# Splitting the window-landing semaphores, reordering the high-part splits, and interleaving the ScalarE and VectorE step schedules in the gated convolution pair

A Trainium2 kernel in raw Bass, reviewed for correctness before it was run.

## The reference

~~~python
import numpy as np
import jax
import jax.numpy as jnp
def _softmax(x, axis=-1):
    return jax.nn.softmax(x, axis=axis)
def _gelu(x):
    return jax.nn.gelu(x, approximate=True)
def _silu(x):
    return jax.nn.silu(x)
def _sigmoid(x):
    return jax.nn.sigmoid(x)
def _layernorm(x, axis=-1, eps=1e-05):
    m = jnp.mean(x, axis=axis, keepdims=True)
    v = jnp.var(x, axis=axis, keepdims=True)
    return (x - m) / jnp.sqrt(v + eps)
def _scatter_add(tgt, idx, src, axis=0):
    return tgt.at[idx].add(src)
def _segment_sum(src, seg, n):
    return jax.ops.segment_sum(src, seg, n)
kernel_name = 'mk_conv_seq_d1_conv_nchw256_r4_849ad8'
def setup_inputs(seed: int=0):
    np.random.seed(seed)
    _w = jnp.asarray
    def _rec_inputs():
        import jax
        import jax.numpy as jnp
        _gk = jax.random.key(seed)
        x = -0.0003957 + 1 * jax.random.normal(jax.random.fold_in(_gk, 1), (16, 64, 56, 56), jnp.float32)
        return x
    x = _rec_inputs()
    def _L0_conv_setup():
        import jax, jax.numpy as jnp
        import numpy as np
        EPS = 1e-05
        CG_GROUPS = 4
        CG_ALPHA = 2.0
        def conv3x3(x, w, stride=1):
            return jax.lax.conv_general_dilated(x, w, window_strides=(stride, stride), padding=((1, 1), (1, 1)), dimension_numbers=('NCHW', 'OIHW', 'NCHW'))
        def qconv_cg(x, w, theta):
            cin = x.shape[1]
            base = cin // CG_GROUPS
            yp = conv3x3(x[:, :base], w[:, :base])
            yr = conv3x3(x[:, base:], w[:, base:])
            d = jax.nn.sigmoid(CG_ALPHA * (yp - theta[None, :, None, None]))
            return yp + d * yr
        def bn(x, gamma, beta, mean, var):
            inv = gamma * jax.lax.rsqrt(var + EPS)
            return x * inv[None, :, None, None] + (beta - mean * inv)[None, :, None, None]
        key = jax.random.key(seed)
        k0, k1, k2 = jax.random.split(key, 3)
        C = 64
        x = jax.random.normal(k0, (16, C, 56, 56), jnp.float32)
        scale = 1.0 / np.sqrt(C * 9)
        w_a = jax.random.normal(k1, (C, C, 3, 3), jnp.float32) * scale
        w_b = jax.random.normal(k2, (C, C, 3, 3), jnp.float32) * scale
        z = jnp.zeros((C,), jnp.float32)
        o = jnp.ones((C,), jnp.float32)
        return dict(x=x, w_a=w_a, theta_a=z, gamma_a=o, beta_a=z, mean_a=z, var_a=o, w_b=w_b, theta_b=z, gamma_b=o, beta_b=z, mean_b=z, var_b=o)
    _L0_conv_all = _L0_conv_setup()
    _L0_conv_in = {k: v for k, v in _L0_conv_all.items() if k in ('w_a', 'theta_a', 'gamma_a', 'beta_a', 'mean_a', 'var_a', 'w_b', 'theta_b', 'gamma_b', 'beta_b', 'mean_b', 'var_b')}
    del _L0_conv_all
    return {'x': x, 'L0_conv_w_a': _L0_conv_in['w_a'], 'L0_conv_theta_a': _L0_conv_in['theta_a'], 'L0_conv_gamma_a': _L0_conv_in['gamma_a'], 'L0_conv_beta_a': _L0_conv_in['beta_a'], 'L0_conv_mean_a': _L0_conv_in['mean_a'], 'L0_conv_var_a': _L0_conv_in['var_a'], 'L0_conv_w_b': _L0_conv_in['w_b'], 'L0_conv_theta_b': _L0_conv_in['theta_b'], 'L0_conv_gamma_b': _L0_conv_in['gamma_b'], 'L0_conv_beta_b': _L0_conv_in['beta_b'], 'L0_conv_mean_b': _L0_conv_in['mean_b'], 'L0_conv_var_b': _L0_conv_in['var_b']}
def reference(x, L0_conv_w_a, L0_conv_theta_a, L0_conv_gamma_a, L0_conv_beta_a, L0_conv_mean_a, L0_conv_var_a, L0_conv_w_b, L0_conv_theta_b, L0_conv_gamma_b, L0_conv_beta_b, L0_conv_mean_b, L0_conv_var_b):
    import jax
    import jax.numpy as jnp
    def _L0_conv_ref(x, w_a, theta_a, gamma_a, beta_a, mean_a, var_a, w_b, theta_b, gamma_b, beta_b, mean_b, var_b):
        import jax, jax.numpy as jnp
        import numpy as np
        EPS = 1e-05
        CG_GROUPS = 4
        CG_ALPHA = 2.0
        def conv3x3(x, w, stride=1):
            return jax.lax.conv_general_dilated(x, w, window_strides=(stride, stride), padding=((1, 1), (1, 1)), dimension_numbers=('NCHW', 'OIHW', 'NCHW'))
        def qconv_cg(x, w, theta):
            cin = x.shape[1]
            base = cin // CG_GROUPS
            yp = conv3x3(x[:, :base], w[:, :base])
            yr = conv3x3(x[:, base:], w[:, base:])
            d = jax.nn.sigmoid(CG_ALPHA * (yp - theta[None, :, None, None]))
            return yp + d * yr
        def bn(x, gamma, beta, mean, var):
            inv = gamma * jax.lax.rsqrt(var + EPS)
            return x * inv[None, :, None, None] + (beta - mean * inv)[None, :, None, None]
        h = jax.nn.relu(bn(qconv_cg(x, w_a, theta_a), gamma_a, beta_a, mean_a, var_a))
        h = bn(qconv_cg(h, w_b, theta_b), gamma_b, beta_b, mean_b, var_b)
        return jax.nn.relu(x + h)
    def _gn(v, G=32, eps=1e-05):
        B_, C_, H_, W_ = v.shape
        g = v.reshape(B_, G, C_ // G, H_, W_)
        m = jnp.mean(g, axis=(2, 3, 4), keepdims=True)
        s = jnp.var(g, axis=(2, 3, 4), keepdims=True)
        return ((g - m) / jnp.sqrt(s + eps)).reshape(v.shape)
    def _ln_c(v, eps=1e-06):
        m = jnp.mean(v, axis=1, keepdims=True)
        s = jnp.var(v, axis=1, keepdims=True)
        return (v - m) / jnp.sqrt(s + eps)
    def _ln_t(v, eps=1e-05):
        m = jnp.mean(v, axis=-1, keepdims=True)
        s = jnp.var(v, axis=-1, keepdims=True)
        return (v - m) / jnp.sqrt(s + eps)
    def _to_tokens(v):
        B_, C_, H_, W_ = v.shape
        return v.reshape(B_, C_, H_ * W_).transpose(0, 2, 1)
    def _from_tokens(t, like):
        B_, C_, H_, W_ = like.shape
        return t.transpose(0, 2, 1).reshape(B_, C_, H_, W_)
    x = _L0_conv_ref(x, L0_conv_w_a, L0_conv_theta_a, L0_conv_gamma_a, L0_conv_beta_a, L0_conv_mean_a, L0_conv_var_a, L0_conv_w_b, L0_conv_theta_b, L0_conv_gamma_b, L0_conv_beta_b, L0_conv_mean_b, L0_conv_var_b)
    return x
_drawn_inputs = setup_inputs
def setup_inputs(seed=0):
    import zlib
    import numpy as np
    out = dict(_drawn_inputs(seed))
    spreads = {'L0_conv_theta_a': (0.0, 0.428),
     'L0_conv_gamma_a': (1.0, 0.2),
     'L0_conv_beta_a': (0.0, 0.1),
     'L0_conv_mean_a': (0.0, 0.1),
     'L0_conv_var_a': (1.0, 0.2),
     'L0_conv_theta_b': (0.0, 0.352),
     'L0_conv_gamma_b': (1.0, 0.2),
     'L0_conv_beta_b': (0.0, 0.1),
     'L0_conv_mean_b': (0.0, 0.1),
     'L0_conv_var_b': (1.0, 0.2)}
    factors = {}
    for name, (base, spread) in spreads.items():
        noise = np.random.default_rng([zlib.crc32(name.encode()), seed]).standard_normal(out[name].shape)
        drawn = base * np.exp(spread * noise) if base else spread * noise
        out[name] = jnp.asarray(drawn.astype(out[name].dtype))
    for name, factor in factors.items():
        out[name] = (out[name] * factor).astype(out[name].dtype)
    return out
~~~

## The kernel before

This version passed the check below.

~~~python
from contextlib import ExitStack
import concourse.bass as bass
from concourse import mybir
ALU = mybir.AluOpType
ACT = mybir.ActivationFunctionType
F32 = mybir.dt.float32
F32R = mybir.dt.float32r
P = 128
EPS = 1e-5
ALPHA = 2.0
GROUPS = 4
TAPS = 3
RING = 4
BANK = 512
def gated_conv_pair_kernel(nc, x, w_a, theta_a, gamma_a, beta_a, mean_a, var_a,
                           w_b, theta_b, gamma_b, beta_b, mean_b, var_b, out):
    B, C, H, W = x.shape
    assert 2 * C == P and H % 8 == 0
    BASE = C // GROUPS
    MID = 2 * BASE
    SLOTS = H // 2
    HALF = SLOTS // 2
    BLK = HALF // 2
    N = BLK * W
    PADW = W + 2
    assert N <= BANK and 4 * MID == P and 8 * BASE == P
    with ExitStack() as ctx:
        def sb(name, shape, dt=F32):
            return ctx.enter_context(nc.sbuf_tensor(name, shape, dt))
        def sem(name):
            return ctx.enter_context(nc.semaphore(name))
        x_pair = sb("x_pair", [P, RING * SLOTS * W])
        h_pair = sb("h_pair", [P, SLOTS, W])
        win_mid = [sb(f"win_mid{k}", [P, SLOTS, W]) for k in range(2)]
        win_be = [sb(f"win_be{k}", [P, SLOTS, W]) for k in range(2)]
        mid_hi = [sb(f"mid_hi{k}", [P, SLOTS, PADW], F32R) for k in range(2)]
        mid_lo = [sb(f"mid_lo{k}", [P, SLOTS, PADW], F32R) for k in range(2)]
        base_hl = [sb(f"base_hl{k}", [P, SLOTS, PADW], F32R) for k in range(2)]
        last_lh = [sb(f"last_lh{k}", [P, SLOTS, PADW], F32R) for k in range(2)]
        base_hh = [sb(f"base_hh{k}", [P, SLOTS, PADW], F32R) for k in range(2)]
        last_hh = [sb(f"last_hh{k}", [P, SLOTS, PADW], F32R) for k in range(2)]
        gate = sb("gate", [P, 2, 2, N])
        gated = sb("gated", [P, 2, 2, N])
        mixed = sb("mixed", [P, 2, 2, N])
        rows_out = sb("rows_out", [P, HALF, 2, W])
        w_nat = [sb(f"w_nat{k}", [C, C, TAPS, TAPS]) for k in range(2)]
        SECTIONS = ((BASE, MID), (0, BASE), (C - BASE, BASE))
        w_pad = [[sb(f"w_pad{k}_{t}", [C, TAPS, TAPS + 2, n]) for t, (c0, n) in enumerate(SECTIONS)]
                 for k in range(2)]
        w_hi = [[sb(f"w_hi{k}_{t}", [P, TAPS, P], F32R) for t in range(3)] for k in range(2)]
        w_lo = [[sb(f"w_lo{k}_{t}", [P, TAPS, P], F32R) for t in range(3)] for k in range(2)]
        w_two = [[sb(f"w_two{k}_{t}", [P, P], F32R) for t in range(1, 3)] for k in range(2)]
        ident = sb("ident", [C, C])
        prm_rows = sb("prm_rows", [10, P])
        prm = sb("prm", [P, 2, 5])
        veps = sb("veps", [P, 2])
        rvar = sb("rvar", [P, 2])
        rstd0 = sb("rstd0", [P, 2])
        sq = sb("sq", [P, 2])
        corr = sb("corr", [P, 2])
        rstd = sb("rstd", [P, 2])
        inv = sb("inv", [P, 2])
        mi = sb("mi", [P, 2])
        shift = sb("shift", [P, 2])
        gate_bias = sb("gate_bias", [P, 2])
        psum = ctx.enter_context(nc.psum_tensor("acc", [P, 8, BANK], F32))
        w_landed = [sem(f"w_landed{c}") for c in "ab"]
        prm_landed = sem("prm_landed")
        ident_ready = sem("ident_ready")
        wpad_ready = sem("wpad_ready")
        wt_ready = sem("wt_ready")
        whi_ready = sem("whi_ready")
        wlo_ready = sem("wlo_ready")
        prmdup_ready = sem("prmdup_ready")
        prmT_ready = sem("prmT_ready")
        rvar_ready = sem("rvar_ready")
        rstd0_ready = sem("rstd0_ready")
        prm_chain = sem("prm_chain")
        consts_ready = sem("consts_ready")
        edges_zero = sem("edges_zero")
        x_landed = sem("x_landed")
        win_landed = [sem(f"win_landed{c}") for c in "ab"]
        hi_ready = [sem(f"hi_ready{c}") for c in "ab"]
        lo_ready = [sem(f"lo_ready{c}") for c in "ab"]
        hh_landed = [[sem(f"hh_landed{c}{g}") for g in range(2)] for c in "ab"]
        wtwo_ready = sem("wtwo_ready")
        yp_ready = [sem(f"yp_ready{c}") for c in "ab"]
        yr_ready = [sem(f"yr_ready{c}") for c in "ab"]
        gate_ready = [sem(f"gate_ready{c}") for c in "ab"]
        gated_ready = [sem(f"gated_ready{c}") for c in "ab"]
        mixed_ready = [sem(f"mixed_ready{c}") for c in "ab"]
        resid_ready = sem("resid_ready")
        h_ready = sem("h_ready")
        out_ready = sem("out_ready")
        out_stored = [sem(f"out_stored{g}") for g in range(2)]
        def halves(i, g):
            return 2 * i + g + 1
        SPLITS = 4
        def splits(i, g, n=SPLITS):
            return 2 * SPLITS * i + SPLITS * g + n
        WIN_DMAS = 4 + 8
        def windows(i):
            return 16 * WIN_DMAS * (i + 1)
        def x_at(i):
            start = (i % RING) * (SLOTS * W)
            return x_pair[:, bass.ds(start, SLOTS * W)]
        def weight_parts(t):
            U, L = slice(P // 2, P), slice(0, P // 2)
            return ((slice(0, P), slice(0, P)),) if t == 0 else ((L, L), (U, L))
        def half_slots(g):
            return slice(g * HALF, (g + 1) * HALF)
        def banks(g, kind):
            b = 4 * g + 2 * kind
            return psum[:, b:b + 2, 0:N]
        FIRST, LAST = 0, B + 1
        def steps(eng, body):
            body(0)
            body(1)
            with eng.Fori(2, B - 2) as i:
                body(i, True)
            for i in range(B - 2, B + 2):
                body(i)
        def on(i, inner, low, high):
            return inner or low <= i < high
        block = ctx.enter_context(nc.Block())
        @block.sync
        def _(sp):
            x_rows = x.rearrange("b c (s q) w -> b q c s w", q=2)
            out_rows = out.rearrange("b c (g s) w -> b g c (s w)", g=2)
            def load_x(i):
                for q in range(2):
                    dst = x_at(i)[q * C:(q + 1) * C, :].rearrange("c (s w) -> c s w", w=W)
                    src = x_rows[bass.ds(i, 1), q].rearrange("b c s w -> (b c) s w")
                    sp.dma_start(dst, src).then_inc(x_landed, 16)
            def load_windows(src, k):
                parts = [(win_mid[k], 0, MID, BASE), (win_be[k], 0, BASE, 0),
                         (win_be[k], P // 2, BASE, C - BASE)]
                for r in range(4):
                    q = (r + 1) % 2
                    off = (r - 1 - q) // 2
                    lo, hi = max(0, -off), min(SLOTS, SLOTS - off)
                    for dst, p0, n, c0 in parts:
                        sp.dma_start(dst[p0 + r * n:p0 + (r + 1) * n, lo:hi, :]
                                     .rearrange("c s w -> c (s w)"),
                                     src[q * C + c0:q * C + c0 + n,
                                         (lo + off) * W:(hi + off) * W]).then_inc(win_landed[k], 16)
            def store(i, g):
                sp.wait_ge(out_ready, 2 * halves(i, g))
                dst = out_rows[bass.ds(i, 1), g].rearrange("b c n -> (b c) n")
                sp.dma_start(dst, rows_out[g * C:(g + 1) * C].rearrange("c s q w -> c (s q w)")
                             ).then_inc(out_stored[g], 16)
            for k, w in enumerate((w_a, w_b)):
                sp.dma_start(w_nat[k][:].rearrange("o i a b -> o (i a b)"),
                             w.rearrange("o i a b -> o (i a b)")).then_inc(w_landed[k], 16)
                if k == 0:
                    load_x(0)
            h_flat = h_pair[:].rearrange("p s w -> p (s w)")
            sp.wait_ge(edges_zero, 1)
            sp.wait_ge(x_landed, 32)
            load_windows(x_at(0), 0)
            load_x(1)
            def body(i, inner=False):
                if on(i, inner, 0, B - 1):
                    sp.wait_ge(x_landed, 32 * (i + 2))
                    sp.wait_ge(lo_ready[0], splits(i, 1))
                    load_windows(x_at(i + 1), 0)
                if on(i, inner, 2, B + 2):
                    store(i - 2, 1)
                if on(i, inner, 0, B - 2):
                    if on(i, inner, 2, B):
                        sp.wait_ge(resid_ready, halves(i - 2, 1))
                    load_x(i + 2)
                if on(i, inner, 0, B):
                    sp.wait_ge(h_ready, halves(i, 1))
                    if on(i, inner, 1, B):
                        sp.wait_ge(lo_ready[1], splits(i - 1, 1))
                    load_windows(h_flat, 1)
                if on(i, inner, 1, B + 1):
                    store(i - 1, 0)
            steps(sp, body)
            for g in range(2):
                sp.wait_ge(out_stored[g], 16 * B)
        @block.gpsimd
        def _(pool):
            rows = [theta_a, gamma_a, beta_a, mean_a, var_a, theta_b, gamma_b, beta_b, mean_b, var_b]
            for n, v in enumerate(rows):
                pool.dma_start(prm_rows[n:n + 1, 0:C], v.rearrange("(a c) -> a c", a=1)
                               ).then_inc(prm_landed, 16)
            nc.gpsimd.memset(ident[:], 0.0).then_inc(ident_ready, 1)
            pool.wait_ge(ident_ready, 1)
            nc.gpsimd.affine_select(out=ident[:], in_=ident[:], compare_op=ALU.not_equal, fill=1.0,
                                    base=0, pattern=[[-1, C]], channel_multiplier=1
                                    ).then_inc(ident_ready, 1)
            def spread(k, i):
                flat_from = last_lh[k][P // 2:P].rearrange("p s w -> p (s w)").bitcast(F32)
                flat_to = last_hh[k][:].rearrange("p s w -> p (s w)").bitcast(F32)
                for g in range(2):
                    a, z = g * HALF * PADW, (g + 1) * HALF * PADW
                    pool.wait_ge(hi_ready[k], splits(i, g))
                    for half in range(2):
                        pool.dma_start(flat_to[half * (P // 2):(half + 1) * (P // 2), a:z - 1],
                                       flat_from[:, a + half:z - 1 + half]
                                       ).then_inc(hh_landed[k][g], 16)
            spread(0, 0)
            def body(i, inner=False):
                if on(i, inner, 1, B + 1):
                    spread(1, i - 1)
                if on(i, inner, 0, B - 1):
                    spread(0, i + 1)
            steps(pool, body)
        @block.tensor
        def _(pe):
            pe.wait_ge(ident_ready, 2)
            for k in range(2):
                for t, (c0, n) in enumerate(SECTIONS):
                    pe.wait_ge(wpad_ready, 2 * (3 * k + t + 1))
                    for dx in range(TAPS):
                        for q in range(2):
                            last = pe.transpose(
                                psum[0:4 * n, 3 * k + t, (2 * dx + q) * C:(2 * dx + q + 1) * C],
                                w_pad[k][t][:, dx, 1 - q:5 - q, :].rearrange("o r c -> o (r c)"),
                                ident[:])
                    last.then_inc(wt_ready, 1)
            pe.wait_ge(prmdup_ready, 1)
            pe.transpose(psum[:, 6, 0:10], prm_rows[:, :], ident[0:10, 0:10]).then_inc(prmT_ready, 1)
            pe.wait_ge(wtwo_ready, 8)
            pe.wait_ge(rvar_ready, 1)
            def conv(k, i, g):
                taps = range(TAPS)
                mid_h, mid_l, base, last = mid_hi[k], mid_lo[k], base_hl[k], last_lh[k]
                yp = [(base, w_hi[k][1][:, dx], dx) for dx in taps]
                yp += [(base, w_lo[k][1][:, 2], 2), (base_hh[k], w_two[k][0][:], 0)]
                yr = [(mid_h, w_hi[k][0][:, dx], dx) for dx in taps]
                yr += [(mid_h, w_lo[k][0][:, dx], dx) for dx in taps]
                yr += [(mid_l, w_hi[k][0][:, dx], dx) for dx in taps]
                yr += [(last, w_hi[k][2][:, dx], dx) for dx in taps]
                yr += [(last, w_lo[k][2][:, 2], 2), (last_hh[k], w_two[k][1][:], 0)]
                pe.wait_ge(lo_ready[k], splits(i, g))
                for kind, units, done in ((0, yp, yp_ready[k]), (1, yr, yr_ready[k])):
                    for u, (m, w, dx) in enumerate(units):
                        if m is last_hh[k]:
                            pe.wait_ge(hh_landed[k][g], 32 * (i + 1))
                        for b in range(2):
                            s0 = g * HALF + b * BLK
                            mm = pe.matmul(psum[:, 4 * g + 2 * kind + b, 0:N], w,
                                           m[:, s0:s0 + BLK, dx:dx + W],
                                           start=(u == 0), stop=(u == len(units) - 1))
                    mm.then_inc(done, 1)
            def body(i, inner=False):
                for g in range(2):
                    if on(i, inner, 0, B):
                        if on(i, inner, 2, B):
                            pe.wait_ge(mixed_ready[1], halves(i - 2, g))
                        conv(0, i, g)
                for g in range(2):
                    if on(i, inner, 1, B + 1):
                        if on(i, inner, 0, B):
                            pe.wait_ge(mixed_ready[0], halves(i, g))
                        else:
                            pe.wait_ge(mixed_ready[1], halves(i - 2, g))
                        conv(1, i - 1, g)
            steps(pe, body)
        @block.scalar
        def _(act):
            for n in range(6):
                act.wait_ge(wt_ready, n + 1)
                for dst, src in weight_parts(n % 3):
                    nc.scalar.activation(w_hi[n // 3][n % 3][dst].rearrange("p t m -> p (t m)"),
                                         psum[src, n, 0:TAPS * P], ACT.Copy).then_inc(whi_ready, 1)
            act.wait_ge(rvar_ready, 2)
            nc.scalar.activation(rstd0[:], rvar[:], ACT.Sqrt).then_inc(rstd0_ready, 1)
            def split_hi(k, i, g, inner):
                s = half_slots(g)
                if on(i, inner, 1, B):
                    act.wait_ge(yr_ready[k], halves(i - 1, g))
                if g == 0:
                    act.wait_ge(win_landed[k], windows(i))
                for dst, src in ((mid_hi[k][:], win_mid[k][:]),
                                 (base_hl[k][0:P // 2], win_be[k][0:P // 2]),
                                 (base_hh[k][0:P // 2], win_be[k][0:P // 2]),
                                 (last_lh[k][P // 2:P], win_be[k][P // 2:P])):
                    nc.scalar.activation(dst[:, s, 1:1 + W], src[:, s, :], ACT.Copy
                                         ).then_inc(hi_ready[k], 1)
            def open_gate(k, i, g):
                act.wait_ge(yp_ready[k], halves(i, g))
                nc.scalar.activation(gate[:, g], banks(g, 0), ACT.Sigmoid, scale=ALPHA,
                                     bias=gate_bias[:, k:k + 1]).then_inc(gate_ready[k], 1)
            def norm_h(i, g, inner):
                act.wait_ge(mixed_ready[0], halves(i, g))
                if on(i, inner, 1, B):
                    act.wait_ge(win_landed[1], windows(i - 1))
                nc.scalar.activation(h_pair[:, half_slots(g), :].rearrange("p (b s) w -> p b (s w)", b=2),
                                     mixed[:, g], ACT.Relu, scale=inv[:, 0:1],
                                     bias=shift[:, 0:1]).then_inc(h_ready, 1)
            def finish(i, g, inner):
                act.wait_ge(resid_ready, halves(i, g))
                if on(i, inner, 1, B):
                    act.wait_ge(out_stored[g], 16 * i)
                for q in range(2):
                    nc.scalar.activation(
                        rows_out[g * C:(g + 1) * C, :, q, :],
                        gated[q * C:(q + 1) * C, g].rearrange("c b (s w) -> c (b s) w", w=W),
                        ACT.Relu, bias=shift[q * C:(q + 1) * C, 1:2]).then_inc(out_ready, 1)
            act.wait_ge(edges_zero, 1)
            split_hi(0, 0, 0, False)
            split_hi(0, 0, 1, False)
            act.wait_ge(consts_ready, 1)
            def body(i, inner=False):
                if on(i, inner, 0, B):
                    open_gate(0, i, 0)
                if on(i, inner, 2, B + 2):
                    finish(i - 2, 1, inner)
                for g in range(2):
                    if on(i, inner, 1, B + 1):
                        split_hi(1, i - 1, g, inner)
                if on(i, inner, 0, B):
                    norm_h(i, 0, inner)
                    open_gate(0, i, 1)
                    norm_h(i, 1, inner)
                if on(i, inner, 1, B + 1):
                    open_gate(1, i - 1, 0)
                for g in range(2):
                    if on(i, inner, 0, B - 1):
                        split_hi(0, i + 1, g, inner)
                if on(i, inner, 1, B + 1):
                    open_gate(1, i - 1, 1)
                    finish(i - 1, 0, inner)
            steps(act, body)
        @block.vector
        def _(dve):
            for k in range(2):
                for t in (win_mid[k], win_be[k]):
                    for s in (0, SLOTS - 1):
                        nc.vector.memset(t[:, s, :], 0.0)
                for t in (mid_hi[k], mid_lo[k], base_hl[k], last_lh[k], base_hh[k]):
                    last = nc.vector.memset(t[:, :, 0:PADW:PADW - 1].bitcast(F32), 0.0)
            last.then_inc(edges_zero, 1)
            for k in range(2):
                dve.wait_ge(w_landed[k], 16)
                for t, (c0, n) in enumerate(SECTIONS):
                    nc.vector.memset(w_pad[k][t][:, :, 0:5:4, :], 0.0).then_inc(wpad_ready, 1)
                    nc.vector.tensor_copy(w_pad[k][t][:, :, 1:4, :],
                                          w_nat[k][:, c0:c0 + n].rearrange("o i a b -> o b a i")
                                          ).then_inc(wpad_ready, 1)
            dve.wait_ge(prm_landed, 160)
            nc.vector.tensor_copy(prm_rows[:, C:P], prm_rows[:, 0:C]).then_inc(prmdup_ready, 1)
            chain = [0]
            def link(ins):
                chain[0] += 1
                ins.then_inc(prm_chain, 1)
                dve.wait_ge(prm_chain, chain[0])
            dve.wait_ge(prmT_ready, 1)
            nc.vector.tensor_copy(prm[:].rearrange("p k n -> p (k n)"), psum[:, 6, 0:10]
                                  ).then_inc(rvar_ready, 1)
            dve.wait_ge(rvar_ready, 1)
            theta, gamma, beta, mean, var = (prm[:, :, n] for n in range(5))
            link(nc.vector.tensor_scalar(veps[:], var, EPS, None, ALU.add))
            nc.vector.reciprocal(rvar[:], veps[:]).then_inc(rvar_ready, 1)
            made = 0
            for n in range(6):
                made += len(weight_parts(n % 3))
                dve.wait_ge(whi_ready, made)
                for dst, src in weight_parts(n % 3):
                    hi = w_hi[n // 3][n % 3][dst].rearrange("p t m -> p (t m)")
                    nc.vector.tensor_tensor(w_lo[n // 3][n % 3][dst].rearrange("p t m -> p (t m)"),
                                            psum[src, n, 0:TAPS * P], hi.bitcast(F32), ALU.subtract
                                            ).then_inc(wlo_ready, 1)
            dve.wait_ge(wlo_ready, made)
            for k in range(2):
                for t in range(1, 3):
                    for h in range(2):
                        part = slice(h * (P // 2), (h + 1) * (P // 2))
                        nc.vector.tensor_copy(w_two[k][t - 1][part], w_lo[k][t][part, h].bitcast(F32)
                                              ).then_inc(wtwo_ready, 1)
            dve.wait_ge(rstd0_ready, 1)
            link(nc.vector.tensor_tensor(sq[:], rstd0[:], rstd0[:], ALU.mult))
            link(nc.vector.tensor_tensor(corr[:], sq[:], veps[:], ALU.mult))
            link(nc.vector.tensor_scalar(corr[:], corr[:], -0.5, 1.5, ALU.mult, ALU.add))
            link(nc.vector.tensor_tensor(rstd[:], rstd0[:], corr[:], ALU.mult))
            link(nc.vector.tensor_tensor(inv[:], gamma, rstd[:], ALU.mult))
            link(nc.vector.tensor_tensor(mi[:], mean, inv[:], ALU.mult))
            link(nc.vector.tensor_tensor(shift[:], beta, mi[:], ALU.subtract))
            nc.vector.tensor_scalar(gate_bias[:], theta, -ALPHA, None, ALU.mult
                                    ).then_inc(consts_ready, 1)
            def split_lo(k, i, g):
                s = half_slots(g)
                mid, be = win_mid[k], win_be[k]
                U, L = slice(P // 2, P), slice(0, P // 2)
                for n, (dst, src, hi) in ((1, (mid_lo[k][:], mid[:], mid_hi[k][:])),
                                          (2, (base_hl[k][U], be[L], base_hl[k][L])),
                                          (4, (last_lh[k][L], be[U], last_lh[k][U]))):
                    dve.wait_ge(hi_ready[k], splits(i, g, n))
                    nc.vector.tensor_tensor(dst[:, s, 1:1 + W], src[:, s, :],
                                            hi[:, s, 1:1 + W].bitcast(F32), ALU.subtract
                                            ).then_inc(lo_ready[k], 1)
                nc.vector.tensor_copy(base_hh[k][U, s, 0:W], be[L, s, :]).then_inc(lo_ready[k], 1)
            def mix(k, i, g, inner):
                dve.wait_ge(gate_ready[k], halves(i, g))
                dve.wait_ge(yr_ready[k], halves(i, g))
                if k == 0:
                    if on(i, inner, 2, B):
                        dve.wait_ge(out_ready, 2 * halves(i - 2, g))
                else:
                    if on(i, False, B - 1, B) and not inner:
                        dve.wait_ge(out_ready, 2 * halves(i - 1, g))
                nc.vector.tensor_tensor(gated[:, g], gate[:, g], banks(g, 1), ALU.mult
                                        ).then_inc(gated_ready[k], 1)
                dve.wait_ge(gated_ready[k], halves(i, g))
                if k == 1:
                    dve.wait_ge(h_ready, halves(i + 1, g) if (inner or i + 1 < B) else 2 * B)
                nc.vector.tensor_tensor(mixed[:, g], gated[:, g], banks(g, 0), ALU.add
                                        ).then_inc(mixed_ready[k], 1)
                if k == 1:
                    dve.wait_ge(mixed_ready[1], halves(i, g))
                    xs = x_at(i).rearrange("p (g b n) -> p g b n", g=2, b=2)[:, g]
                    nc.vector.scalar_tensor_tensor(gated[:, g], mixed[:, g], inv[:, 1:2], xs,
                                                   ALU.mult, ALU.add).then_inc(resid_ready, 1)
            dve.wait_ge(edges_zero, 1)
            for g in range(2):
                split_lo(0, 0, g)
            def body(i, inner=False):
                if on(i, inner, 2, B + 2):
                    mix(1, i - 2, 1, inner)
                for g in range(2):
                    if on(i, inner, 1, B + 1):
                        split_lo(1, i - 1, g)
                for g in range(2):
                    if on(i, inner, 0, B):
                        mix(0, i, g, inner)
                for g in range(2):
                    if on(i, inner, 0, B - 1):
                        split_lo(0, i + 1, g)
                if on(i, inner, 1, B + 1):
                    mix(1, i - 1, 0, inner)
            steps(dve, body)
_PARAMS = [f"L0_conv_{n}_{c}" for c in "ab" for n in ("w", "theta", "gamma", "beta", "mean", "var")]
_INS = ["x"] + _PARAMS
def kernel(**inputs):
    import numpy as _np
    import concourse.bacc as _bacc
    from concourse import mybir as _mybir
    from concourse.bass_utils import run_bass_kernel_spmd as _run
    nc = _bacc.Bacc("TRN2", target_bir_lowering=False, num_devices=1)
    arrays, args = {}, []
    for name in _INS:
        a = _np.ascontiguousarray(inputs[name])
        arrays[f"in_{name}_dram"] = a
        args.append(nc.dram_tensor(f"in_{name}_dram", a.shape, _mybir.dt.from_np(a.dtype), kind="ExternalInput").ap())
    shape = inputs["x"].shape
    args.append(nc.dram_tensor("out_0_dram", shape, _mybir.dt.from_np(_np.dtype("float32")), kind="ExternalOutput").ap())
    gated_conv_pair_kernel(nc, *args)
    r = _run(nc, [arrays], core_ids=[0])
    return r.results[0]["out_0_dram"]
~~~

## The change

The change lets each engine start on a half image as soon as the pieces it needs exist. Window DMAs now signal `mid_landed` and `be_landed` separately, the `last_lh` high part is produced before the `base_hh` copy, and that copy is deferred behind gate and normalisation work. ScalarE and VectorE interleave the two convolutions by half so that TensorE waits less. Consumers that relied on an indirect ordering now wait on `hi_ready` directly.

~~~diff
--- before.py
+++ after.py
@@ -78,9 +78,10 @@
         prm_chain = sem("prm_chain")
         consts_ready = sem("consts_ready")
         edges_zero = sem("edges_zero")
         x_landed = sem("x_landed")
-        win_landed = [sem(f"win_landed{c}") for c in "ab"]
+        mid_landed = [sem(f"mid_landed{c}") for c in "ab"]
+        be_landed = [sem(f"be_landed{c}") for c in "ab"]
         hi_ready = [sem(f"hi_ready{c}") for c in "ab"]
         lo_ready = [sem(f"lo_ready{c}") for c in "ab"]
         hh_landed = [[sem(f"hh_landed{c}{g}") for g in range(2)] for c in "ab"]
         wtwo_ready = sem("wtwo_ready")
@@ -97,11 +98,10 @@
             return 2 * i + g + 1
         SPLITS = 4
         def splits(i, g, n=SPLITS):
             return 2 * SPLITS * i + SPLITS * g + n
-        WIN_DMAS = 4 + 8
-        def windows(i):
-            return 16 * WIN_DMAS * (i + 1)
+        def windows(i, dmas):
+            return 16 * dmas * (i + 1)
         def x_at(i):
             start = (i % RING) * (SLOTS * W)
             return x_pair[:, bass.ds(start, SLOTS * W)]
         def weight_parts(t):
@@ -132,19 +132,19 @@
                     dst = x_at(i)[q * C:(q + 1) * C, :].rearrange("c (s w) -> c s w", w=W)
                     src = x_rows[bass.ds(i, 1), q].rearrange("b c s w -> (b c) s w")
                     sp.dma_start(dst, src).then_inc(x_landed, 16)
             def load_windows(src, k):
-                parts = [(win_mid[k], 0, MID, BASE), (win_be[k], 0, BASE, 0),
-                         (win_be[k], P // 2, BASE, C - BASE)]
-                for r in range(4):
-                    q = (r + 1) % 2
-                    off = (r - 1 - q) // 2
-                    lo, hi = max(0, -off), min(SLOTS, SLOTS - off)
-                    for dst, p0, n, c0 in parts:
+                for dst, p0, n, c0, landed in ((win_mid[k], 0, MID, BASE, mid_landed[k]),
+                                               (win_be[k], 0, BASE, 0, be_landed[k]),
+                                               (win_be[k], P // 2, BASE, C - BASE, be_landed[k])):
+                    for r in range(4):
+                        q = (r + 1) % 2
+                        off = (r - 1 - q) // 2
+                        lo, hi = max(0, -off), min(SLOTS, SLOTS - off)
                         sp.dma_start(dst[p0 + r * n:p0 + (r + 1) * n, lo:hi, :]
                                      .rearrange("c s w -> c (s w)"),
                                      src[q * C + c0:q * C + c0 + n,
-                                         (lo + off) * W:(hi + off) * W]).then_inc(win_landed[k], 16)
+                                         (lo + off) * W:(hi + off) * W]).then_inc(landed, 16)
             def store(i, g):
                 sp.wait_ge(out_ready, 2 * halves(i, g))
                 dst = out_rows[bass.ds(i, 1), g].rearrange("b c n -> (b c) n")
                 sp.dma_start(dst, rows_out[g * C:(g + 1) * C].rearrange("c s q w -> c (s q w)")
@@ -161,8 +161,9 @@
             load_x(1)
             def body(i, inner=False):
                 if on(i, inner, 0, B - 1):
                     sp.wait_ge(x_landed, 32 * (i + 2))
+                    sp.wait_ge(hi_ready[0], splits(i, 1))
                     sp.wait_ge(lo_ready[0], splits(i, 1))
                     load_windows(x_at(i + 1), 0)
                 if on(i, inner, 2, B + 2):
                     store(i - 2, 1)
@@ -172,8 +173,9 @@
                     load_x(i + 2)
                 if on(i, inner, 0, B):
                     sp.wait_ge(h_ready, halves(i, 1))
                     if on(i, inner, 1, B):
+                        sp.wait_ge(hi_ready[1], splits(i - 1, 1))
                         sp.wait_ge(lo_ready[1], splits(i - 1, 1))
                     load_windows(h_flat, 1)
                 if on(i, inner, 1, B + 1):
                     store(i - 1, 0)
@@ -195,9 +197,9 @@
                 flat_from = last_lh[k][P // 2:P].rearrange("p s w -> p (s w)").bitcast(F32)
                 flat_to = last_hh[k][:].rearrange("p s w -> p (s w)").bitcast(F32)
                 for g in range(2):
                     a, z = g * HALF * PADW, (g + 1) * HALF * PADW
-                    pool.wait_ge(hi_ready[k], splits(i, g))
+                    pool.wait_ge(hi_ready[k], splits(i, g, 3))
                     for half in range(2):
                         pool.dma_start(flat_to[half * (P // 2):(half + 1) * (P // 2), a:z - 1],
                                        flat_from[:, a + half:z - 1 + half]
                                        ).then_inc(hh_landed[k][g], 16)
@@ -234,8 +236,9 @@
                 yr += [(mid_h, w_lo[k][0][:, dx], dx) for dx in taps]
                 yr += [(mid_l, w_hi[k][0][:, dx], dx) for dx in taps]
                 yr += [(last, w_hi[k][2][:, dx], dx) for dx in taps]
                 yr += [(last, w_lo[k][2][:, 2], 2), (last_hh[k], w_two[k][1][:], 0)]
+                pe.wait_ge(hi_ready[k], splits(i, g))
                 pe.wait_ge(lo_ready[k], splits(i, g))
                 for kind, units, done in ((0, yp, yp_ready[k]), (1, yr, yr_ready[k])):
                     for u, (m, w, dx) in enumerate(units):
                         if m is last_hh[k]:
@@ -268,18 +271,20 @@
                     nc.scalar.activation(w_hi[n // 3][n % 3][dst].rearrange("p t m -> p (t m)"),
                                          psum[src, n, 0:TAPS * P], ACT.Copy).then_inc(whi_ready, 1)
             act.wait_ge(rvar_ready, 2)
             nc.scalar.activation(rstd0[:], rvar[:], ACT.Sqrt).then_inc(rstd0_ready, 1)
-            def split_hi(k, i, g, inner):
+            def split_hi(k, i, g, inner, parts=range(SPLITS)):
                 s = half_slots(g)
-                if on(i, inner, 1, B):
+                U, L = slice(P // 2, P), slice(0, P // 2)
+                if 0 in parts and on(i, inner, 1, B):
                     act.wait_ge(yr_ready[k], halves(i - 1, g))
-                if g == 0:
-                    act.wait_ge(win_landed[k], windows(i))
-                for dst, src in ((mid_hi[k][:], win_mid[k][:]),
-                                 (base_hl[k][0:P // 2], win_be[k][0:P // 2]),
-                                 (base_hh[k][0:P // 2], win_be[k][0:P // 2]),
-                                 (last_lh[k][P // 2:P], win_be[k][P // 2:P])):
+                for n in parts:
+                    if g == 0 and n == 0:
+                        act.wait_ge(mid_landed[k], windows(i, 4))
+                    if g == 0 and n == 1:
+                        act.wait_ge(be_landed[k], windows(i, 8))
+                    dst, src = ((mid_hi[k][:], win_mid[k][:]), (base_hl[k][L], win_be[k][L]),
+                                (last_lh[k][U], win_be[k][U]), (base_hh[k][L], win_be[k][L]))[n]
                     nc.scalar.activation(dst[:, s, 1:1 + W], src[:, s, :], ACT.Copy
                                          ).then_inc(hi_ready[k], 1)
             def open_gate(k, i, g):
                 act.wait_ge(yp_ready[k], halves(i, g))
@@ -287,9 +292,10 @@
                                      bias=gate_bias[:, k:k + 1]).then_inc(gate_ready[k], 1)
             def norm_h(i, g, inner):
                 act.wait_ge(mixed_ready[0], halves(i, g))
                 if on(i, inner, 1, B):
-                    act.wait_ge(win_landed[1], windows(i - 1))
+                    act.wait_ge(mid_landed[1], windows(i - 1, 4))
+                    act.wait_ge(be_landed[1], windows(i - 1, 8))
                 nc.scalar.activation(h_pair[:, half_slots(g), :].rearrange("p (b s) w -> p b (s w)", b=2),
                                      mixed[:, g], ACT.Relu, scale=inv[:, 0:1],
                                      bias=shift[:, 0:1]).then_inc(h_ready, 1)
             def finish(i, g, inner):
@@ -305,27 +311,32 @@
             split_hi(0, 0, 0, False)
             split_hi(0, 0, 1, False)
             act.wait_ge(consts_ready, 1)
             def body(i, inner=False):
-                if on(i, inner, 0, B):
-                    open_gate(0, i, 0)
-                if on(i, inner, 2, B + 2):
-                    finish(i - 2, 1, inner)
+                a, b, after = on(i, inner, 0, B), on(i, inner, 1, B + 1), on(i, inner, 0, B - 1)
+                before = on(i, inner, 2, B + 2)
                 for g in range(2):
-                    if on(i, inner, 1, B + 1):
-                        split_hi(1, i - 1, g, inner)
-                if on(i, inner, 0, B):
-                    norm_h(i, 0, inner)
-                    open_gate(0, i, 1)
-                    norm_h(i, 1, inner)
-                if on(i, inner, 1, B + 1):
-                    open_gate(1, i - 1, 0)
+                    if b:
+                        split_hi(1, i - 1, g, inner, range(3))
+                    if a:
+                        open_gate(0, i, g)
+                    if g == 0 and before:
+                        finish(i - 2, 1, inner)
+                    if g == 1 and a:
+                        norm_h(i, 0, inner)
+                    if b:
+                        split_hi(1, i - 1, g, inner, [3])
                 for g in range(2):
-                    if on(i, inner, 0, B - 1):
-                        split_hi(0, i + 1, g, inner)
-                if on(i, inner, 1, B + 1):
-                    open_gate(1, i - 1, 1)
-                    finish(i - 1, 0, inner)
+                    if after:
+                        split_hi(0, i + 1, g, inner, range(3))
+                    if b:
+                        open_gate(1, i - 1, g)
+                    if g == 0 and a:
+                        norm_h(i, 1, inner)
+                    if g == 1 and b:
+                        finish(i - 1, 0, inner)
+                    if after:
+                        split_hi(0, i + 1, g, inner, [3])
             steps(act, body)
         @block.vector
         def _(dve):
             for k in range(2):
@@ -387,9 +398,9 @@
                 mid, be = win_mid[k], win_be[k]
                 U, L = slice(P // 2, P), slice(0, P // 2)
                 for n, (dst, src, hi) in ((1, (mid_lo[k][:], mid[:], mid_hi[k][:])),
                                           (2, (base_hl[k][U], be[L], base_hl[k][L])),
-                                          (4, (last_lh[k][L], be[U], last_lh[k][U]))):
+                                          (3, (last_lh[k][L], be[U], last_lh[k][U]))):
                     dve.wait_ge(hi_ready[k], splits(i, g, n))
                     nc.vector.tensor_tensor(dst[:, s, 1:1 + W], src[:, s, :],
                                             hi[:, s, 1:1 + W].bitcast(F32), ALU.subtract
                                             ).then_inc(lo_ready[k], 1)
@@ -418,21 +429,25 @@
             dve.wait_ge(edges_zero, 1)
             for g in range(2):
                 split_lo(0, 0, g)
             def body(i, inner=False):
+                a, b, after = on(i, inner, 0, B), on(i, inner, 1, B + 1), on(i, inner, 0, B - 1)
                 if on(i, inner, 2, B + 2):
                     mix(1, i - 2, 1, inner)
-                for g in range(2):
-                    if on(i, inner, 1, B + 1):
-                        split_lo(1, i - 1, g)
-                for g in range(2):
-                    if on(i, inner, 0, B):
-                        mix(0, i, g, inner)
-                for g in range(2):
-                    if on(i, inner, 0, B - 1):
-                        split_lo(0, i + 1, g)
-                if on(i, inner, 1, B + 1):
+                if b:
+                    split_lo(1, i - 1, 0)
+                if a:
+                    mix(0, i, 0, inner)
+                if b:
+                    split_lo(1, i - 1, 1)
+                if a:
+                    mix(0, i, 1, inner)
+                if after:
+                    split_lo(0, i + 1, 0)
+                if b:
                     mix(1, i - 1, 0, inner)
+                if after:
+                    split_lo(0, i + 1, 1)
             steps(dve, body)
 _PARAMS = [f"L0_conv_{n}_{c}" for c in "ab" for n in ("w", "theta", "gamma", "beta", "mean", "var")]
 _INS = ["x"] + _PARAMS
 def kernel(**inputs):
~~~

## The check

The check is the build for the chip, then a run in the instruction-level simulator with its race detector on. The run must end, and the outputs must be finite and agree with the reference within bounds. The ways it can end:

A. it passes
B. a data race: two accesses to the same memory (SBUF, PSUM or DRAM) that nothing orders, a PSUM bank conflict among them
C. a semaphore race: a wait that different increments can meet, or an increment or clear that is not ordered with a wait and can change what the wait sees
D. deadlock or hang: instructions wait on each other for ever, whether the build finds the cycle, the simulator stops, or the run times out
E. NaN or inf turns up in an output or on the way
F. wrong values: finite, but they differ from the reference by more than the check allows
G. a read of memory that was never written or still holds another tile's data, or an access out of bounds
H. the build refuses the kernel: no space, an operand or instruction that the hardware rules do not allow, or a check of the builder such as low-precision accumulation
I. the chip stops the program with an error

## The review, before the run

Sizes: B=16, SLOTS=28, HALF=14, N=392. `splits(i,g,n)` is 8i+4g+n.

**`hi_ready` under deferral (least trusted).** Part 3 is now issued later, so counts keep their meaning only if nothing of the same k overtakes it. In ScalarE `body`, each k runs g=0 parts 0–2, g=0 `[3]`, g=1 parts 0–2, g=1 `[3]`. Count n therefore still means parts 0..n-1.
- VectorE needs `mid_hi` (n=1), `base_hl` (n=2) and `last_lh` (now n=3). Part 2 is `last_lh`, so n=3 is right.
- GpSimd's `spread` reads only `last_lh[U]`, and `splits(i, g, 3)` covers it.
- `base_hh[L]` is part 3. `lo_ready` no longer implies it, but `conv` adds `pe.wait_ge(hi_ready[k], splits(i, g))`.
- Window reuse also needs part 3 finished, since it reads `win_be[L]`. Both `load_windows` calls now wait on `hi_ready` and `lo_ready` for (i,1) or (i-1,1).

**Overwriting split buffers.** Part 0 of each half waits `yr_ready[k]` at `halves(i-1,g)`. The later `[3]` call skips that wait, but follows it on ScalarE. VectorE and `spread` inherit the ordering through `hi_ready`. `last_lh[U]` is not rewritten while `spread` reads it, because TensorE waits `hh_landed` at 32(i+1) before raising `yr_ready`.

**DMA semaphores.** Per `load_windows`, `mid_landed` gets 4×16=64 and `be_landed` 8×16=128. The waits are `windows(i,4)`=64(i+1) and `windows(i,8)`=128(i+1). The next batch is issued only after all eight `hi_ready` steps of the previous image, which follow both waits. No partial sum of two batches can satisfy a wait. `norm_h` waits for both before rewriting `h_pair`.

**PSUM and shared tiles.** `conv(1,i-1,g)` waits `mixed_ready[0]` at `halves(i,g)` (in body 16, `mixed_ready[1]` at `halves(14,g)`), and `conv(0,i,g)` waits `mixed_ready[1]` at `halves(i-2,g)`. The unguarded case is `conv(0,1,g)`. It needs `lo_ready[0]` of (1,g), and in VectorE body 0 both `mix(0,0,*)` still precede `split_lo(0,1,*)`. For g=0, `hi_ready[0]`=12 also comes after `norm_h(0,1)`. `gate` is rewritten only after such a conv. `gated` is protected by `out_ready` at 2·halves(i-2,g) in `mix(0,i,g)`, and `mixed` by `h_ready` in `mix(1,i,g)` for i < B-1. Moving `finish(i-2,1)` keeps `out_ready` in order: (i-2,1) early in body i, (i-1,0) at its end.

**Deadlock, body i.**
- ScalarE first needs h windows i-1, issued in SP body i-1 from events of that body only.
- `open_gate(0,i,0)` needs `conv(0,i,0)`, whose inputs were completed in body i-1.
- `finish(i-2,1)` needs `mix(1,i-2,1)`, first in VectorE's body.
- `norm_h(i,0)` needs `mix(0,i,0)`, which sits behind only `split_lo(1,i-1,0)` and the preceding mix. Those need ScalarE work already issued.
- `split_lo(1,i-1,1)` needs ScalarE parts issued before `norm_h(i,0)`.
- `split_hi(0,i+1,0)` needs x windows i+1, issued at the start of SP body i from body i-1 splits.
- `open_gate(1,i-1,0)` needs `conv(1,i-1,0)`, with `hi_ready[1]`, `lo_ready[1]` and `mixed_ready[0]` all raised by earlier work.
- `mix(1,i-1,0)` needs that gate and `norm_h(i,0)`. `finish(i-1,0)` then follows.

No edge points forward.

**Ends of the range.** Body 0 has no b work and body 1 skips the `yr_ready` wait for image 0. Body 15 has no `after`. Body 16 runs the last k=1 splits, `finish(14,1)` and `finish(15,0)`. Body 17 runs `finish(15,1)`. The final stores total 16·B per half.

**Ring and x.** `load_x(i+2)` still waits `resid_ready` for (i-2,1). `resid_ready` stays ordered, g=0 then g=1.

**Reads, shapes, numerics.** `spread` stays inside its half: g=0 reads flat columns up to 811 of 812. Pad columns were zeroed before ScalarE's `edges_zero` wait. Operand slices, dtypes and matmul order are unchanged. Two more semaphores remain below the 256 on the core, of which some are reserved. New symbolic waits have the same linear form as the old ones.

Chances: A 92%, B 3%, C 1%, D 2%, E 0.3%, F 0.7%, G 0.3%, H 0.6%, I 0.1%.

Forecast: A.

## The result

The version passed the check.

## An earlier try

An earlier version of this change failed with a data race:

~~~text
RaceCondition: Single-core race (core 0)
WRITE(win_be0) without proper synchronization with prior op READ(win_be0) which is Activation instruction #19, but this WRITE is only synchronized with Activation instructions through #18. The current op is SDMA packets on HWDGE queue of SP (qSPDynamicHW) engines 0,1,2,3,4,5,6,7,8,9,10,11,12,13,14,15 (#22 on engine 0).
Prior Instruction I-1411 : ACT Activation out=[dt.float32r@base_hh0_set+813:[[1624, 64], [58, 14], [1, 56]]] in=[dt.float32@win_be0_set+784:[[1568, 64], [1, 784]], 0, 1, 0] func=ActivationFunctionType.Copy  update:S[hi_readya]++1
Current Instruction I-78 :  SP DMACopy out=[dt.float32@win_be0_set+56:[[1568, 16], [1, 1512]]] in=[dt.float32@x_pair_set+402976:[[6272, 16], [1, 1512]]] queue=qSPDynamicHW mode=Copy oob_is_err=True cce_op=AluOpType.bypass single_packet=False ant_dge_precooked=False  update:S[be_landeda]+=16
~~~

From that version to this one:

~~~diff
--- before.py
+++ after.py
@@ -162,6 +162,7 @@
             def body(i, inner=False):
                 if on(i, inner, 0, B - 1):
                     sp.wait_ge(x_landed, 32 * (i + 2))
+                    sp.wait_ge(hi_ready[0], splits(i, 1))
                     sp.wait_ge(lo_ready[0], splits(i, 1))
                     load_windows(x_at(i + 1), 0)
                 if on(i, inner, 2, B + 2):
@@ -173,6 +174,7 @@
                 if on(i, inner, 0, B):
                     sp.wait_ge(h_ready, halves(i, 1))
                     if on(i, inner, 1, B):
+                        sp.wait_ge(hi_ready[1], splits(i - 1, 1))
                         sp.wait_ge(lo_ready[1], splits(i - 1, 1))
                     load_windows(h_flat, 1)
                 if on(i, inner, 1, B + 1):
~~~

## Which parts matter

Each of these was run through the same check:

- the change without its part at lines 199 to 238 (from `pool.wait_ge(hi_ready[k], splits(i, g))`) of the kernel before: failed with a data race ("RaceCondition: Single-core race (core 0) / READ(base_hh0) without proper synchronization with prior op WRITE(base_hh0) which is Activation instruction #15, but this READ is only synchronized with Activation instructions through #14. / Prior Instruction I-1395 : ACT Activation out=[dt.float32r@base_hh0_set+1:[[1624, 64], [58, 14], [1, 56]]] in=[dt.float32@win_be0_set:[[1568, 64], [1, 784]], 0, 1, 0] func=ActivationFunctionType.Copy  update:S[hi_readya]++1")

## Why

The change deliberately removes one implication. In the version before, VectorE's third split step waited on `hi_ready` with n=4, so `lo_ready` at `splits(i, g)` meant that all four ScalarE copies of that half were done. Now `last_lh` is part 2, `base_hh[L]` is part 3, and the VectorE wait is n=3. `lo_ready` therefore says nothing about that half's `base_hh[L]` copy, which writes `base_hh[L]` and reads `win_be[L]`. Every consumer that leaned on the old implication needs that ordering from some other wait, and two such places are decided by runs.

**TensorE's read of `base_hh`.** `conv` uses `(base_hh[k], w_two[k][0][:], 0)` as the last `yp` unit. What orders it is `pe.wait_ge(hi_ready[k], splits(i, g))`. The run without the part at lines 199 to 238 raced on `READ(base_hh0)`, covered only through #14 while the writer is #15. ScalarE issues ten `w_hi` copies and one Sqrt, then four splits for image 0, g=0. So #15 is the `base_hh` copy of that half and #14 is `last_lh`, exactly what n=3 reaches. The left-out part also put the GpSimd wait back to four splits. That could not help: `hh_landed` is awaited only at the last `yr` unit, after `yp` has read `base_hh`.

**Reuse of `win_be`.** The earlier try lacked both new SP waits. Its race is `WRITE(win_be0)` against Activation #19, ordered only through #18. By the same count, #19 is the `base_hh` copy of image 0, g=1. The DMA's source offset 402976 is 64·6272+1568, so it loads image 1 in SP body 0. `sp.wait_ge(hi_ready[0], splits(i, 1))` closes this by asking for 8 instead of an implied 7.

The second SP wait, on `hi_ready[1]`, was added in the same step, and no run isolates it. In ScalarE's body, `norm_h(i, 1, inner)` follows the k=1 `[3]` call for g=1. SP has already waited `h_ready` at `halves(i, 1)`, so this wait reads as redundant under the present order. Moving `norm_h(i, 1)` ahead of that call would make it necessary (not run).

**Counts on one semaphore.** `splits(i, g, n)` means parts 0 to n-1 only because ScalarE finishes `[3]` of one half before it starts part 0 of the next half of the same k. Deferring `[3]` past the next half would make the counts name the wrong copies (not run). The n=3 waits in VectorE and in `spread` also need `last_lh` to be third; with the old tuple order they would pass before it was written (not run).

**Split landing semaphores.** One batch adds 64 to `mid_landed` and 128 to `be_landed`, and the waits are 64(i+1) and 128(i+1). For images after the first, the next batch starts only after the previous image's splits, which follow both waits. No partial sum of two batches can satisfy a wait.

**Overwriting split tiles.** Only part 0 waits `yr_ready`. The later `[3]` call follows it in ScalarE order, and VectorE inherits it through `hi_ready`.

**Deadlock.** In body i, `norm_h(i, 1)` now sits behind `split_hi(0, i + 1, 0, ...)`, which needs x windows i+1. SP issues those at the start of its body i, before its wait on `h_ready`. Placing that load after the `h_ready` wait would make SP wait on ScalarE while ScalarE waits on SP (not run).

The evidence does not show whether the GpSimd n=3 wait gains time, nor whether each interleaving is needed.

## On a chip

The simulator pass does not show that the new interleaving shortens TensorE's waits on a chip, nor that the float32r high and low parts round there as they do in the simulator; nothing shown covers either. The completion waits themselves are explicit in the code, and each DMA wait asks for a whole batch, which agrees with the Trainium skill's page "DMA: Bandwidth & Descriptors" that only the full increment means the data has landed.

## The review in hindsight

The forecast was right. The deciding step was the first section, which followed the deferred copy to its two exposed accesses: "`lo_ready` no longer implies it, but `conv` adds `pe.wait_ge(hi_ready[k], splits(i, g))`" and "Window reuse also needs part 3 finished, since it reads `win_be[L]`." The left-out run raced at the first place and the earlier try at the second.

One thing the review leaves unsaid: the two SP waits are not equally needed, though both reloads do need part 3 finished, as it says. Only the `hi_ready[0]` one matches the race shown. The `hi_ready[1]` one is already implied by `h_ready` at `halves(i, 1)`, because ScalarE issues `norm_h(i, 1)` after the k=1 copies. This does not alter the verdict.

## What to carry to other kernels

When a producer's steps are reordered and a consumer's wait is lowered, list everything that relied on the old, larger count through a second semaphore: readers of the delayed output, and also writers that reuse the delayed step's input. Here those were TensorE's read of `base_hh` and SP's reload of `win_be`, and leaving out either group of waits gave a data race short by exactly one ScalarE instruction. A wait that comes later in the consumer, such as `hh_landed` before the last unit, does not protect an earlier read.
